# Semaphore counting for the block-accumulate pipeline and the slot convolution loops, shifted so that every loop wait starts from one

A Trainium2 kernel in raw Bass, reviewed for correctness before it was run.

## The reference

~~~python
import numpy as np
import jax
import jax.numpy as jnp
def _softmax(x, axis=-1):
    return jax.nn.softmax(x, axis=axis)
def _gelu(x):
    return jax.nn.gelu(x, approximate=True)
def _silu(x):
    return jax.nn.silu(x)
def _sigmoid(x):
    return jax.nn.sigmoid(x)
def _layernorm(x, axis=-1, eps=1e-05):
    m = jnp.mean(x, axis=axis, keepdims=True)
    v = jnp.var(x, axis=axis, keepdims=True)
    return (x - m) / jnp.sqrt(v + eps)
def _scatter_add(tgt, idx, src, axis=0):
    return tgt.at[idx].add(src)
def _segment_sum(src, seg, n):
    return jax.ops.segment_sum(src, seg, n)
kernel_name = 'mk_prb_d2_jaxref_r8_95a273'
def setup_inputs(seed: int=0):
    np.random.seed(seed)
    _w = jnp.asarray
    def _L0_attn_setup():
        import jax, jax.numpy as jnp
        import numpy as np
        B, T, C = (8, 128, 256)
        def wkv(time_decay, time_first, k, v):
            w = -jnp.exp(time_decay)
            u = time_first
            b, t, c = k.shape
            k_t = jnp.transpose(k, (1, 0, 2))
            v_t = jnp.transpose(v, (1, 0, 2))
            def step(carry, kv):
                p, q, o = carry
                kt, vt = kv
                no = jnp.maximum(o, u + kt)
                A = jnp.exp(o - no)
                Bc = jnp.exp(u + kt - no)
                y = (A * p + Bc * vt) / (A * q + Bc)
                no2 = jnp.maximum(w + o, kt)
                A2 = jnp.exp(w + o - no2)
                B2 = jnp.exp(kt - no2)
                return ((A2 * p + B2 * vt, A2 * q + B2, no2), y)
            init = (jnp.zeros((b, c), k.dtype), jnp.zeros((b, c), k.dtype), jnp.full((b, c), -1e+38, k.dtype))
            _, y = jax.lax.scan(step, init, (k_t, v_t))
            return jnp.transpose(y, (1, 0, 2))
        key = jax.random.key(seed)
        k1, k2, k3, k4, k5 = jax.random.split(key, 5)
        x = jax.random.normal(k1, (B, T, C), dtype=jnp.float32)
        W_rvk = jax.random.normal(k2, (3 * C, C), dtype=jnp.float32) / np.sqrt(C).astype(np.float32)
        W_out = jax.random.normal(k3, (C, C), dtype=jnp.float32) / np.sqrt(C).astype(np.float32)
        time_decay = jax.random.normal(k4, (C,), dtype=jnp.float32) * 0.1
        time_first = jax.random.normal(k5, (C,), dtype=jnp.float32) * 0.1
        return {'x': x, 'W_rvk': W_rvk, 'W_out': W_out, 'time_decay': time_decay, 'time_first': time_first}
    _L0_attn_in = _L0_attn_setup()
    def _L0_ffn_setup():
        import jax, jax.numpy as jnp
        import numpy as np
        D_MODEL = 256
        D_FF = 1024
        N_EXPERTS = 4
        B, S = (2, 256)
        key = jax.random.key(seed)
        ks = jax.random.split(key, 6)
        scale = 0.02
        return {'hidden_states': jax.random.normal(ks[0], (B, S, D_MODEL), dtype=jnp.float32), 'Wr': jax.random.normal(ks[1], (D_MODEL, N_EXPERTS), dtype=jnp.float32) * scale, 'br': jnp.zeros((N_EXPERTS,), dtype=jnp.float32), 'Wg': jax.random.normal(ks[2], (N_EXPERTS, D_MODEL, D_FF), dtype=jnp.float32) * scale, 'Wu': jax.random.normal(ks[3], (N_EXPERTS, D_MODEL, D_FF), dtype=jnp.float32) * scale, 'Wd': jax.random.normal(ks[4], (N_EXPERTS, D_FF, D_MODEL), dtype=jnp.float32) * scale}
    _L0_ffn_in = _L0_ffn_setup()
    def _L1_attn_setup():
        import jax, jax.numpy as jnp
        import numpy as np
        key = jax.random.key(seed)
        k1, k2, k3, k4 = jax.random.split(key, 4)
        batch, n_channels, t = (4, 256, 256)
        n_blocks, block_size, ks = (128, 64, 16)
        n_block_row = n_channels // block_size
        x = jax.random.normal(k1, (batch, n_channels, t), dtype=jnp.float32)
        block_values = jax.random.normal(k2, (n_blocks, block_size, block_size, ks), dtype=jnp.float32) * 0.05
        cols = jax.random.randint(k3, (n_blocks,), 0, n_block_row, dtype=jnp.int32)
        rows = jax.random.randint(k4, (n_blocks,), 0, n_block_row, dtype=jnp.int32)
        return {'x': x, 'block_values': block_values, 'cols': cols, 'rows': rows}
    _L1_attn_in = _L1_attn_setup()
    def _L1_ffn_setup():
        import jax, jax.numpy as jnp
        import numpy as np
        def ternary_quantize(t, threshold, scale):
            return jnp.where(t > threshold, scale, jnp.where(t < -threshold, -scale, 0.0)).astype(t.dtype)
        key = jax.random.key(seed)
        k1, k2, k3 = jax.random.split(key, 3)
        B, S, D = (4, 512, 256)
        x = jax.random.normal(k1, (B, S, D), dtype=jnp.float32)
        weight = jax.random.normal(k2, (D, D), dtype=jnp.float32) * 0.02
        rram_variation = jax.random.normal(k3, (D, D), dtype=jnp.float32) * 0.05
        return {'x': x, 'weight': weight, 'rram_variation': rram_variation}
    _L1_ffn_in = _L1_ffn_setup()
    _d = {'L0_attn_x': _L0_attn_in['x'], 'L0_attn_W_rvk': _L0_attn_in['W_rvk'], 'L0_attn_W_out': _L0_attn_in['W_out'], 'L0_attn_time_decay': _L0_attn_in['time_decay'], 'L0_attn_time_first': _L0_attn_in['time_first'], 'L0_ffn_Wr': _L0_ffn_in['Wr'], 'L0_ffn_br': _L0_ffn_in['br'], 'L0_ffn_Wg': _L0_ffn_in['Wg'], 'L0_ffn_Wu': _L0_ffn_in['Wu'], 'L0_ffn_Wd': _L0_ffn_in['Wd'], 'L1_attn_block_values': _L1_attn_in['block_values'], 'L1_attn_cols': _L1_attn_in['cols'], 'L1_attn_rows': _L1_attn_in['rows'], 'L1_ffn_weight': _L1_ffn_in['weight'], 'L1_ffn_rram_variation': _L1_ffn_in['rram_variation']}
    _x0 = _d['L0_attn_x']
    _d['L0_attn_x'] = jax.random.normal(jax.random.fold_in(jax.random.key(seed), 1), (2, 1024, 256), dtype=_x0.dtype)
    del _x0
    return _d
def reference(L0_attn_x, L0_attn_W_rvk, L0_attn_W_out, L0_attn_time_decay, L0_attn_time_first, L0_ffn_Wr, L0_ffn_br, L0_ffn_Wg, L0_ffn_Wu, L0_ffn_Wd, L1_attn_block_values, L1_attn_cols, L1_attn_rows, L1_ffn_weight, L1_ffn_rram_variation):
    def _L0_attn_ref(x, W_rvk, W_out, time_decay, time_first):
        import jax, jax.numpy as jnp
        import numpy as np
        B, T, C = (8, 128, 256)
        def wkv(time_decay, time_first, k, v):
            w = -jnp.exp(time_decay)
            u = time_first
            b, t, c = k.shape
            k_t = jnp.transpose(k, (1, 0, 2))
            v_t = jnp.transpose(v, (1, 0, 2))
            def step(carry, kv):
                p, q, o = carry
                kt, vt = kv
                no = jnp.maximum(o, u + kt)
                A = jnp.exp(o - no)
                Bc = jnp.exp(u + kt - no)
                y = (A * p + Bc * vt) / (A * q + Bc)
                no2 = jnp.maximum(w + o, kt)
                A2 = jnp.exp(w + o - no2)
                B2 = jnp.exp(kt - no2)
                return ((A2 * p + B2 * vt, A2 * q + B2, no2), y)
            init = (jnp.zeros((b, c), k.dtype), jnp.zeros((b, c), k.dtype), jnp.full((b, c), -1e+38, k.dtype))
            _, y = jax.lax.scan(step, init, (k_t, v_t))
            return jnp.transpose(y, (1, 0, 2))
        rvk = jnp.einsum('btc,dc->btd', x, W_rvk)
        r, v, k = jnp.split(rvk, 3, axis=-1)
        y = jax.nn.sigmoid(r) * wkv(time_decay, time_first, k, v)
        return jnp.einsum('btc,dc->btd', y, W_out)
    def _L0_ffn_ref(hidden_states, Wr, br, Wg, Wu, Wd):
        import jax, jax.numpy as jnp
        import numpy as np
        D_MODEL = 256
        D_FF = 1024
        N_EXPERTS = 4
        B, S = (2, 256)
        b, s, d = hidden_states.shape
        x = hidden_states.reshape(-1, d)
        logits = x @ Wr + br
        probs = jax.nn.softmax(logits, axis=-1)
        top_w, top_idx = jax.lax.top_k(probs, 1)
        g = jnp.einsum('td,edf->tef', x, Wg)
        u = jnp.einsum('td,edf->tef', x, Wu)
        h = jax.nn.silu(g) * u
        y = jnp.einsum('tef,efd->ted', h, Wd)
        sel = jnp.take_along_axis(y, top_idx[:, :, None], axis=1)[:, 0]
        out = sel * top_w
        return out.reshape(b, s, d)
    def _L1_attn_ref(x, block_values, cols, rows):
        import jax, jax.numpy as jnp
        import numpy as np
        batch, n_channels, t = x.shape
        n_blocks, bs, _, ks = block_values.shape
        n_block_row = -(-n_channels // bs)
        pad = n_block_row * bs - n_channels
        if pad > 0:
            x = jnp.pad(x, ((0, 0), (0, pad), (0, 0)))
        xb = x.reshape(batch, n_block_row, bs, t)
        x_unfold = xb[:, cols].reshape(batch, n_blocks * bs, t)
        W = block_values.reshape(n_blocks * bs, bs, ks)
        o = jax.lax.conv_general_dilated(x_unfold, W, window_strides=(1,), padding=[(ks - 1, 0)], dimension_numbers=('NCH', 'OIH', 'NCH'), feature_group_count=n_blocks)
        o = o.reshape(batch, n_blocks, bs, t)
        y = jnp.zeros((batch, n_block_row, bs, t), o.dtype).at[:, rows].add(o)
        y = y.reshape(batch, n_block_row * bs, t)
        return y[:, :n_channels, :]
    def _L1_ffn_ref(x, weight, rram_variation):
        import jax, jax.numpy as jnp
        import numpy as np
        def ternary_quantize(t, threshold, scale):
            return jnp.where(t > threshold, scale, jnp.where(t < -threshold, -scale, 0.0)).astype(t.dtype)
        TH_X, SC_X = (0.33, 0.5)
        TH_W, SC_W = (0.2, 0.6)
        x_q = ternary_quantize(x, TH_X, SC_X)
        w_q = ternary_quantize(weight, TH_W, SC_W)
        w_rram = w_q + rram_variation
        return jnp.einsum('bsd,od->bso', x_q, w_rram)
    x = L0_attn_x
    xn = _layernorm(x, axis=-1)
    x = x + _L0_attn_ref(xn, L0_attn_W_rvk, L0_attn_W_out, L0_attn_time_decay, L0_attn_time_first) + _L0_ffn_ref(xn, L0_ffn_Wr, L0_ffn_br, L0_ffn_Wg, L0_ffn_Wu, L0_ffn_Wd)
    xn = _layernorm(x, axis=-1)
    x = x + _L1_attn_ref(xn, L1_attn_block_values, L1_attn_cols, L1_attn_rows) + _L1_ffn_ref(xn, L1_ffn_weight, L1_ffn_rram_variation)
    return x
_drawn_inputs = setup_inputs
def setup_inputs(seed=0):
    import zlib
    import numpy as np
    out = dict(_drawn_inputs(seed))
    spreads = {'L0_ffn_br': (0.0, 0.8)}
    factors = {'L0_attn_time_decay': 3.544,
     'L0_attn_time_first': 4.308,
     'L0_ffn_Wr': 5.293,
     'L0_ffn_Wg': 4.446,
     'L0_ffn_Wu': 4.409,
     'L0_ffn_Wd': 4.425}
    for name, (base, spread) in spreads.items():
        noise = np.random.default_rng([zlib.crc32(name.encode()), seed]).standard_normal(out[name].shape)
        drawn = base * np.exp(spread * noise) if base else spread * noise
        out[name] = jnp.asarray(drawn.astype(out[name].dtype))
    for name, factor in factors.items():
        out[name] = (out[name] * factor).astype(out[name].dtype)
    return out
~~~

## The kernel before

This version passed the check below.

Parts that the change does not touch are left out, as marked.

~~~python
from contextlib import ExitStack
import numpy as np
import concourse.bass as bass
from concourse import mybir
F32 = mybir.dt.float32
I32 = mybir.dt.int32
ALU = mybir.AluOpType
ACT = mybir.ActivationFunctionType
AX = mybir.AxisListType
ds = bass.ds
P = 128
BATCH, SEQ, C = 2, 1024, 256
NT = BATCH * SEQ // P
KC = C // P
NE, FF = 4, 1024
KF = FF // P
MT = NT + NE - 1
LOADS = MT + 2
QT = 512
ROUNDS = BATCH * SEQ // QT
NBLK, BS, KS = 128, 64, 16
NROW = SEQ // BS
TAPS = KS // 2
SPAN = C + TAPS
XW = C + KS
SLOTS = 16
BW = KS * BS // 2
RING = 3
TH_X, TH_W, SC_W = 0.33, 0.2, 0.6
EPS = 1e-5
UNIT = 19
RP = 6
# ... lines 33 to 35 left out
def build(nc, x, w_rvk, w_out, decay, first, w_r, b_r, w_g, w_u, w_d, blocks, cols, rows, w_t, rram, out):
    x_v = x.rearrange("(i p) c -> p i c", p=P)
    out_v = out.rearrange("(i p) c -> p i c", p=P)
    slots_x = nc.dram_tensor("slots_x", (LOADS * P, C), F32).ap()
    slots_y = nc.dram_tensor("slots_y", (MT * P, C), F32).ap()
    with ExitStack() as ctx:
        def sb(name, shape, dt=F32):
            return ctx.enter_context(nc.sbuf_tensor(name, shape, dt))
        def bank(name):
            return ctx.enter_context(nc.psum_tensor(name, [P, 512], F32))
        def sem(name):
            return ctx.enter_context(nc.semaphore(name))
# ... lines 48 to 63 left out
        tr = sb("tr", [P, KC, NT * P])
        acc = sb("acc", [P, (SLOTS + 1) * BW])
        x_in = acc[:, 0:NT * C].rearrange("p (i c) -> p i c", i=NT)
        xn = acc[:, NT * C:2 * NT * C].rearrange("p (i c) -> p i c", i=NT)
        accs = acc[:, :].rearrange("p (g w) -> p g w", w=BW)
        ring = sb("ring", [P, RING, BW])
        wk = sb("wk", [P, 6 * QT + 3 * (QT + 1) + 3 * QT])
        kvr = wk[:, 0:6 * QT].rearrange("p (c a t) -> p c a t", c=KC, a=3)
# ... lines 72 to 100 left out
        tiles = sb("tiles", [P, LOADS])
        rows_i = sb("rows_i", [P, NBLK], I32)
        cols_i = sb("cols_i", [P, NBLK], I32)
        rc_i = sb("rc_i", [P, 2], I32)
        slot_i = sb("slot_i", [P, NBLK], I32)
        spill = sb("spill", [P, NBLK])
        srow_i = sb("srow_i", [P, SLOTS], I32)
        scol_i = sb("scol_i", [P, SLOTS], I32)
        pairs_i = sb("pairs_i", [P, 1], I32)
        pos_i = sb("pos_i", [P, NT], I32)
# ... lines 111 to 138 left out
        col_b = b3[:, 384:512]
        sel = opq[:, 0, 0:SLOTS]
        sm = opq[:, 1, 0:16]
        keyc, seenc, firstc, fidx, gid, rowf, colf = (sm[:, n:n + 1] for n in range(7))
        wbuf = h[:, :].rearrange("p (n w) -> p n w", n=2)
        spare = th[:, 0, :]
        shifted = h_t[:, :, :].rearrange("p k n -> p (k n)").rearrange("p (n b c) -> p n b c", n=2, b=BATCH)
        res = ring[:, 0:2, :].rearrange("p n (b c) -> p n b c", b=BATCH)
        pg = [bank("pg0"), bank("pg1")]
        pu = [bank("pu0"), bank("pu1")]
        pt = [bank("pt0"), bank("pt1")]
        py = bank("py")
        pr = bank("pr")
        four = [pg[0], pu[0], pg[1], pu[1]]
        six = four + pt
        dense_bank = pu + [py, pr]
        s_x = [sem(f"s_x{n}") for n in range(4)]
        s_c = sem("s_c")
        s_zf = sem("s_zf")
        s_we = [sem(f"s_we{n}") for n in range(NE)]
        s_wt = sem("s_wt")
        s_k = sem("s_k")
        s_p = sem("s_p")
        s_ve = sem("s_ve")
        s_sd = sem("s_sd")
        s_xn = sem("s_xn")
        s_tp = sem("s_tp")
        s_ta = sem("s_ta")
        s_tv = sem("s_tv")
        s_lg = sem("s_lg")
        s_sub = sem("s_sub")
        s_el = sem("s_el")
        s_oh = sem("s_oh")
        s_cn = sem("s_cn")
        s_pos = sem("s_pos")
        s_fb = sem("s_fb")
        s_gp = sem("s_gp")
        s_gd = sem("s_gd")
        s_gt = sem("s_gt")
        s_cv = sem("s_cv")
        s_sc = sem("s_sc")
        s_sl = sem("s_sl")
        s_bk = [sem(f"s_bk{n}") for n in range(RING)]
        s_ba = sem("s_ba")
        s_xs = sem("s_xs")
        s_xt = sem("s_xt")
        s_xe = sem("s_xe")
        s_gu = sem("s_gu")
        s_th = sem("s_th")
        s_ha = sem("s_ha")
        s_h = sem("s_h")
        s_tr = sem("s_tr")
        s_ht = sem("s_ht")
        s_y = sem("s_y")
        s_ye = sem("s_ye")
        s_ys = [sem("s_ys0"), sem("s_ys1")]
        s_rv = sem("s_rv")
        s_re = sem("s_re")
        s_wk = sem("s_wk")
        s_ex = sem("s_ex")
        s_cu = sem("s_cu")
        s_l1 = sem("s_l1")
        s_gy = [sem(f"s_gy{n}") for n in range(4)]
        s_zz = sem("s_zz")
        s_at = sem("s_at")
        s_e = sem("s_e")
        s_a1 = sem("s_a1")
        s_v1 = sem("s_v1")
        s_q1 = sem("s_q1")
        s_ln = sem("s_ln")
        s_xq = sem("s_xq")
        s_xca = sem("s_xca")
        s_xcv = sem("s_xcv")
        s_w1 = sem("s_w1")
        s_qt = sem("s_qt")
        s_qe = sem("s_qe")
        s_f = sem("s_f")
        s_fa = sem("s_fa")
        s_wb = sem("s_wb")
        s_zp = sem("s_zp")
        s_za = sem("s_za")
        s_sd2 = sem("s_sd2")
        s_sp = sem("s_sp")
        s_sv = sem("s_sv")
        s_sh = sem("s_sh")
        s_fz = sem("s_fz")
        s_o = [sem("s_o0"), sem("s_o1")]
        block = ctx.enter_context(nc.Block())
        N_CONST = 10
        N_SMALL = 9
        def stepper(s):
            count = [0]
            def step(eng, ins):
                ins.then_inc(s, 1)
                count[0] += 1
                eng.wait_ge(s, count[0])
            return step
        ROUND_TILES = 4
        PIECES = [(0, 1), (2, None), (3, 4), (5, None)]
        DONE = [0, 2, 3, 5]
        TAIL = 1 + ROUND_TILES * (ROUNDS - 1)
        PEEL = 2
        @block.sync
        def _(sp):
            for n in range(4):
                sp.dma_start(x_in[:, 4 * n:4 * n + 4, :], x_v[:, 4 * n:4 * n + 4, :]).then_inc(s_x[n], 16)
            sp.wait_ge(s_k, 1)
            sp.dma_start(slots_x.rearrange("(i p) c -> p i c", p=P),
                         zero.unsqueeze(1).to_broadcast([P, LOADS, C])).then_inc(s_zf, 16)
            for e in range(NE):
                sp.dma_start(wg[:, e], w_g[e].rearrange("(k p) f -> p k f", p=P)).then_inc(s_we[e], 16)
                sp.dma_start(wu[:, e], w_u[e].rearrange("(k p) f -> p k f", p=P)).then_inc(s_we[e], 16)
                sp.dma_start(wd[:, e], w_d[e].rearrange("(k p) c -> p k c", p=P)).then_inc(s_we[e], 16)
                if e:
                    sp.wait_ge(s_we[e - 1], 48)
                    sp.sem_inc(s_wt, 1)
            sp.wait_ge(s_we[NE - 1], 48)
            sp.sem_inc(s_wt, 1)
            for n in range(RING):
                sp.dma_start(ring[:, n, :], blocks[n]).then_inc(s_bk[n], 16)
            full = NBLK // RING
            def refill(n, slot):
                sp.wait_ge(s_ba, n - RING + 1)
                sp.dma_start(ring[:, slot, :], blocks[ds(n, 1)].rearrange("a p w -> p (a w)"))\
                    .then_inc(s_bk[slot], 16)
            with sp.Fori(1, full) as i:
                for n in range(RING):
                    refill(RING * i + n, n)
            for n in range(full * RING, NBLK):
                refill(n, n % RING)
            sp.wait_ge(s_wk, UNIT * 2 * ROUNDS)
            sp.dma_start(wout_sb, w_out.rearrange("(k p) c -> p k c", p=P)).then_inc(s_l1, 16)
            sp.dma_start(x1, x_v).then_inc(s_l1, 16)
            sp.dma_start(wt_sb, w_t.rearrange("(k p) c -> p k c", p=P)).then_inc(s_l1, 16)
            sp.dma_start(rr_sb, rram.rearrange("(k p) c -> p k c", p=P)).then_inc(s_l1, 16)
            sp.wait_ge(s_cv, 1)
            many = sp.value_load(pairs_i[0:1, 0:1], min_val=0, max_val=NBLK)
            with sp.If(many > SLOTS):
                sp.wait_ge(s_zp, SLOTS)
                sp.wait_ge(s_ht, 2 * MT)
                with sp.Fori(0, NBLK) as n:
                    sp.wait_ge(s_sp, n)
                    sp.dma_start(spare, blocks[ds(n, 1)].rearrange("a p w -> p (a w)")).then_inc(s_sd2, 16)
            for jj in range(NROW // 2):
                sp.wait_ge(s_fz, 3 * jj + 4)
                sp.dma_start(out_v[:, jj:NT:NROW // 2, :], res[:, jj % 2]).then_inc(s_o[jj % 2], 16)
            for n in range(2):
                sp.wait_ge(s_o[n], 16 * (NROW // 4))
        @block.gpsimd
        def _(g):
            step = stepper(s_k)
            step(g, g.memset(zero, 0.0))
            step(g, g.memset(ones[:, :], 1.0))
            step(g, g.memset(ident[:, :], 0.0))
            step(g, g.affine_select(out=ident[:, :], in_=ident[:, :], compare_op=ALU.not_equal, fill=1.0,
                                    base=0, pattern=[[-1, P]], channel_multiplier=1))
            step(g, g.affine_select(out=before[:, :], in_=ones[:, :], compare_op=ALU.is_gt, fill=0.0,
                                    base=0, pattern=[[1, P]], channel_multiplier=-1))
            step(g, g.affine_select(out=after, in_=ones[:, :], compare_op=ALU.is_gt, fill=0.0,
                                    base=0, pattern=[[-1, P]], channel_multiplier=1))
            step(g, g.iota(iota, pattern=[[1, P]], base=0, channel_multiplier=0,
                           allow_small_or_imprecise_dtypes=True))
            step(g, g.iota(iota_r, pattern=[[-1, P]], base=P, channel_multiplier=0,
                           allow_small_or_imprecise_dtypes=True))
            step(g, g.iota(starts[:, :], pattern=[[P, NT]], base=0, channel_multiplier=0,
                           allow_small_or_imprecise_dtypes=True))
            step(g, g.iota(tiles[:, :], pattern=[[1, LOADS]], base=0, channel_multiplier=0,
                           allow_small_or_imprecise_dtypes=True))
            g.wait_ge(s_pos, 1)
            g.wait_ge(s_xn, NT)
            g.wait_ge(s_zf, 16)
            for i in range(NT):
                g.indirect_dma_start(out=slots_x, out_offset=bass.IndirectOffsetOnAxis(ap=pos_i[:, i:i + 1], axis=0),
                                     in_=xn[:, i, :], in_offset=None).then_inc(s_sc, 16)
            g.wait_ge(s_sc, 16 * NT)
            g.wait_ge(s_tp, NT // 2)
            g.memset(acc[:, :], 0.0).then_inc(s_sl, 1)
            g.wait_ge(s_sl, 1)
            g.wait_ge(s_cv, 1)
            def add_block(n, place, turn):
                slot = g.value_load(slot_i[0:1, ds(n, 1)], min_val=0, max_val=SLOTS)
                g.wait_ge(s_bk[place], 16 * turn)
                g.wait_ge(s_ba, n)
                a = accs[:, ds(slot, 1), :].rearrange("p a w -> p (a w)")
                g.tensor_tensor(a, a, ring[:, place, :], ALU.add).then_inc(s_ba, 1)
            with g.Fori(0, NBLK // RING) as i:
                for n in range(RING):
                    add_block(RING * i + n, n, i + 1)
            for n in range(NBLK // RING * RING, NBLK):
                add_block(n, n % RING, n // RING + 1)
            for n in range(2):
                g.wait_ge(s_ys[n], 16 * ((MT + 1 - n) // 2))
            for i in range(NT):
                g.indirect_dma_start(out=yg[:, i, :], out_offset=None, in_=slots_y,
                                     in_offset=bass.IndirectOffsetOnAxis(ap=pos_i[:, i:i + 1], axis=0))\
                    .then_inc(s_gy[i // 4], 16)
            g.memset(xc[:, :, :, 0:KS], 0.0).then_inc(s_zz, 1)
            g.memset(z, 0.0).then_inc(s_zz, 1)
        @block.scalar
        def _(a):
            a.dma_start(wrvk_sb[:, :, :], w_rvk.rearrange("(k p) c -> p k c", p=P)).then_inc(s_c, 16)
            a.dma_start(wr_sb[:, :, :], w_r.rearrange("(k p) e -> p k e", p=P)).then_inc(s_c, 16)
            a.dma_start(br_sb[:, :], b_r.partition_broadcast(P)).then_inc(s_c, 16)
            a.dma_start(dec[:, :], decay).then_inc(s_c, 16)
            a.dma_start(uv[:, :], first).then_inc(s_c, 16)
            a.dma_start(rows_i[:, :], rows.partition_broadcast(P)).then_inc(s_c, 16)
            a.dma_start(cols_i[:, :], cols.partition_broadcast(P)).then_inc(s_c, 16)
            a.dma_start(rc_i[:, 0:1], rows.unsqueeze(1)).then_inc(s_c, 16)
            a.dma_start(rc_i[:, 1:2], cols.unsqueeze(1)).then_inc(s_c, 16)
            a.wait_ge(s_ve, 1)
            a.activation(ve[:, :], ve[:, :], ACT.Sqrt).then_inc(s_sd, 1)
            for n in range(0, NT // 2, 2):
                a.wait_ge(s_tp, n + 1)
                a.activation(tr[:, :, col_of(2 * n):col_of(2 * n) + 2 * P].rearrange("p k (t n) -> p k t n", t=2),
                             four[n % 4][:, :].rearrange("p (t k n) -> p k t n", t=2, k=KC), ACT.Copy)\
                    .then_inc(s_ta, 1)
            a.wait_ge(s_c, 16 * N_SMALL)
            a.activation(wv[:, :], dec[:, :], ACT.Exp).then_inc(s_cu, 1)
            def piece(j, p, src):
# ... lines 358 to 372 left out
            def load_slot_tile(s):
                a.dma_start(xs[:, :], slots_x[ds(s * P, P), :]).then_inc(s_xs, 16)
            def slot_tile_out(s, par):
                a.wait_ge(s_xt, s + 1)
# ... lines 377 to 386 left out
            def y_out(s, par, reuse):
# ... lines 388 to 390 left out
                a.wait_ge(s_ye, s + 1)
                a.dma_start(slots_y[ds(s * P, P), :], y_sb[:, par, :]).then_inc(s_ys[par], 16)
            def tile(s, par, slot2=None, slot3=None, unit=None, first_tile=False, stored=None):
                tanh(s, 0)
# ... lines 395 to 430 left out
                            piece(it + 1, p, pr)
                        slots.append(place)
                    unit = None
                    if jj == 0:
                        def unit(it=it):
                            exps(it * 2 + 1, 1)
                    if jj == 2:
                        def unit(it=it):
                            exps(it * 2 + 2, 0)
                    tile(s, par, slots[0], slots[1], unit, stored=n_before * 16)
            for s in range(TAIL, TAIL + PEEL):
                tile(s, s % 2, unit=(lambda: exps(2 * ROUNDS - 1, 1)) if s == TAIL else None,
                     stored=((s - 1) // 2) * 16)
            with a.Fori(0, (MT - TAIL - PEEL) // 2) as it:
                for jj in range(2):
                    s = it * 2 + (TAIL + PEEL + jj)
                    tile(s, (TAIL + PEEL + jj) % 2, stored=(it + (TAIL + PEEL + jj - 1) // 2) * 16)
            half_t(MT - 1, 1)
            y_out(MT - 1, (MT - 1) % 2, ((MT - 1) // 2) * 16)
            for m in range(4):
                a.wait_ge(s_v1, m + 1)
                a.activation(ve[:, 4 * m:4 * m + 4], ve[:, 4 * m:4 * m + 4], ACT.Sqrt).then_inc(s_q1, 1)
                for i in range(4 * m, 4 * m + 4):
                    b, r = i // 8, 2 * (i % 8)
                    a.wait_ge(s_ln, i + 1)
                    if i == 0:
                        a.wait_ge(s_zz, 1)
                    a.activation(xc[64:128, b, r, KS - 2:KS - 2 + C], xln[0:64, i % 4, :], ACT.Copy).then_inc(s_xca, 1)
                    a.activation(xc[0:64, b, r + 1, KS - 1:KS - 1 + C], xln[64:128, i % 4, :], ACT.Copy)\
                        .then_inc(s_xca, 1)
                    a.wait_ge(s_qt, i + 1)
                    a.activation(tr[:, :, col_of(i):col_of(i) + P],
                                 pt[i % 2][:, 0:KC * P].rearrange("p (k n) -> p k n", k=KC), ACT.Copy).then_inc(s_qe, 1)
            with a.Fori(0, SLOTS // 2) as it:
                for n in range(2):
                    s = it * 2 + n
                    a.wait_ge(s_ba, NBLK)
                    a.wait_ge(s_zp, it * 2)
                    a.activation(wbuf[:, n, :], accs[:, ds(s, 1), :].rearrange("p a w -> p (a w)"), ACT.Copy)\
                        .then_inc(s_wb, 1)
            a.wait_ge(s_za, SLOTS)
            a.wait_ge(s_fz, 1)
            for jj in range(NROW // 2):
                if jj >= 2:
                    a.wait_ge(s_fz, 3 * (jj - 1) + 1)
                a.activation(shifted[0:64, jj % 2], z[64:128, 2 * jj, :, TAPS:TAPS + C], ACT.Copy).then_inc(s_sh, 1)
                a.activation(shifted[64:128, jj % 2], z[0:64, 2 * jj + 1, :, 0:C], ACT.Copy).then_inc(s_sh, 1)
        @block.tensor
        def _(t):
            t.wait_ge(s_k, N_CONST)
            for n in range(NT // 2):
                t.wait_ge(s_xn, 2 * n + 2)
                if n >= 4:
                    if n % 2 == 0:
                        t.wait_ge(s_ta, (n - 4) // 2 + 1)
                    else:
                        t.wait_ge(s_tv, (n - 5) // 2 + 1)
                for tt in range(2):
                    for k in range(KC):
                        q = (tt * KC + k) * P
                        mm = t.transpose(four[n % 4][:, q:q + P], xn[:, 2 * n + tt, k * P:(k + 1) * P], ident[:, :])
                mm.then_inc(s_tp, 1)
            t.wait_ge(s_ta, NT // 4)
            t.wait_ge(s_tv, NT // 4)
            t.wait_ge(s_c, 16 * N_SMALL)
            for i in range(NT):
                for k in range(KC):
                    mm = t.matmul(pr[:, NE * i:NE * i + NE], tr[:, k, col_of(i):col_of(i) + P], wr_sb[:, k, :],
                                  start=(k == 0), stop=(k == KC - 1))
            mm.then_inc(s_lg, 1)
            def piece(j, p, dst):
                c, kind = p // 3, p % 3
                w0 = (2 - kind) * C + c * P
                for k in range(KC):
                    mm = t.matmul(dst[:, :], wrvk_sb[:, k, w0:w0 + P], tr[:, k, ds(j * QT, QT)],
                                  start=(k == 0), stop=(k == KC - 1))
                mm.then_inc(s_rv, 1)
# ... lines 508 to 517 left out
            t.matmul(pr[:, 0:P], ones[:, :], gid_d, start=True, stop=True)
            t.matmul(pr[:, 128:128 + SLOTS], row_b, sel, start=True, stop=True)
            t.matmul(pr[:, 144:144 + SLOTS], col_b, sel, start=True, stop=True)
            t.matmul(pr[:, 160:161], first_b, ones[:, 0:1], start=True, stop=True).then_inc(s_gt, 1)
            def gate_up(s, par, f, e):
                for dst, w in ((pg[f], wg), (pu[f], wu)):
                    for k in range(KC):
                        mm = t.matmul(dst[:, :], xs_t[:, par, k, :],
                                      w[:, ds(e, 1), k, 512 * f:512 * f + 512].rearrange("p a f -> p (a f)"),
                                      start=(k == 0), stop=(k == KC - 1))
                mm.then_inc(s_gu, 1)
# ... lines 529 to 539 left out
            def down(s):
                e = t.value_load(eid_i[0:1, ds(s, 1)], min_val=0, max_val=NE - 1)
                t.wait_ge(s_ht, 2 * s + 2)
                t.wait_ge(s_ye, s)
                for k in range(KF):
                    mm = t.matmul(py[:, 0:C], h_t[:, k, :], wd[:, ds(e, 1), k, :].rearrange("p a c -> p (a c)"),
                                  start=(k == 0), stop=(k == KF - 1))
                mm.then_inc(s_y, 1)
            def tile(s, par, pieces_before, slot2=None, slot3=None, first_tile=False):
                e = t.value_load(eid_i[0:1, ds(s, 1)], min_val=0, max_val=NE - 1)
                t.wait_ge(s_wt, e + 1)
                t.wait_ge(s_xe, s + 1)
# ... lines 552 to 603 left out
                mm.then_inc(s_at, 1)
            def dense(i):
                t.wait_ge(s_qe, i + 1)
                if i >= 4:
                    t.wait_ge(s_fa, i - 3)
                for k in range(KC):
                    mm = t.matmul(dense_bank[i % 4][:, 0:C], tr[:, k, col_of(i):col_of(i) + P], wt_sb[:, k, :],
                                  start=(k == 0), stop=(k == KC - 1))
                mm.then_inc(s_f, 1)
            for i in range(4):
                attend(i)
            t.wait_ge(s_w1, 1)
            for i in range(NT):
                t.wait_ge(s_xq, i + 1)
                if i >= 2:
                    t.wait_ge(s_qe, i - 1)
                for k in range(KC):
                    mm = t.transpose(pt[i % 2][:, k * P:(k + 1) * P], xq[:, i % 4, k * P:(k + 1) * P], ident[:, :])
                mm.then_inc(s_qt, 1)
                if i:
                    dense(i - 1)
                if i + 4 < NT:
                    attend(i + 4)
            dense(NT - 1)
            t.wait_ge(s_xca, 2 * NT)
            t.wait_ge(s_xcv, 2 * NT)
            t.wait_ge(s_fa, NT)
            t.wait_ge(s_a1, NT)
            pz = [(pg[0], pg[1]), (pu[0], pu[1])]
            def conv(w, c, banks):
                for b in range(BATCH):
                    for j in range(TAPS // 2):
                        mm = t.matmul(banks[b][:, 0:SPAN], w[:, j * P:(j + 1) * P],
                                      xc[:, b, ds(c, 1), 2 * j:2 * j + SPAN].rearrange("p a u -> p (a u)"),
                                      start=(j == 0), stop=(j == TAPS // 2 - 1))
                return mm
            with t.Fori(0, SLOTS // 2) as it:
                for n in range(2):
                    s = it * 2 + n
                    c = t.value_load(scol_i[0:1, ds(s, 1)], min_val=0, max_val=NROW - 1)
                    t.wait_ge(s_wb, s + 1)
                    t.wait_ge(s_za, it * 2)
                    conv(wbuf[:, n, :], c, pz[n]).then_inc(s_zp, 1)
            many = t.value_load(pairs_i[0:1, 0:1], min_val=0, max_val=NBLK)
            with t.If(many > SLOTS):
                with t.Fori(0, NBLK) as n:
                    c = t.value_load(cols_i[0:1, ds(n, 1)], min_val=0, max_val=NROW - 1)
                    t.wait_ge(s_sd2, n * 16 + 16)
                    t.wait_ge(s_sv, n)
                    t.wait_ge(s_za, SLOTS)
                    conv(spare, c, pz[0]).then_inc(s_sp, 1)
        @block.vector
        def _(v):
            step = stepper(s_p)
            v.wait_ge(s_k, N_CONST)
            for n in range(4):
                v.wait_ge(s_x[n], 16)
                for i in range(4 * n, 4 * n + 4):
                    ins = v.bn_stats(stats[:, i, :], x_in[:, i, :])
            step(v, ins)
            for i in range(NT):
                ins = v.bn_aggr(mv[:, i, :], stats[:, i, :])
            step(v, ins)
            v.tensor_scalar(ve[:, :], mv[:, :, 1], EPS, None, ALU.add).then_inc(s_ve, 1)
            v.wait_ge(s_sd, 1)
            step(v, v.reciprocal(rstd[:, :], ve[:, :]))
            for i in range(NT):
                v.tensor_scalar(xn[:, i, :], x_in[:, i, :], mv[:, i, 0:1], rstd[:, i:i + 1], ALU.subtract, ALU.mult)\
                    .then_inc(s_xn, 1)
            for n in range(1, NT // 2, 2):
                v.wait_ge(s_tp, n + 1)
                v.tensor_copy(tr[:, :, col_of(2 * n):col_of(2 * n) + 2 * P].rearrange("p k (t n) -> p k t n", t=2),
                              four[n % 4][:, :].rearrange("p (t k n) -> p k t n", t=2, k=KC)).then_inc(s_tv, 1)
            v.wait_ge(s_c, 16 * N_SMALL)
            v.wait_ge(s_lg, 1)
            step(v, v.tensor_tensor(lg, pr[:, 0:64].rearrange("p (i e) -> p i e", e=NE),
                                    br_sb[:, :].unsqueeze(1).to_broadcast([P, NT, NE]), ALU.add))
            step(v, v.tensor_reduce(mx, lg, AX.X, ALU.max))
            v.tensor_tensor(lg, lg, mx.unsqueeze(2).to_broadcast([P, NT, NE]), ALU.subtract).then_inc(s_sub, 1)
            v.wait_ge(s_sub, 1)
            step(v, v.tensor_scalar(eq, lg, 0.0, None, ALU.is_ge))
            step(v, v.tensor_copy(oh[:, :, 0], eq[:, :, 0]))
            step(v, v.tensor_copy(seen, eq[:, :, 0]))
            for e in range(1, NE):
                ins = v.tensor_tensor(oh[:, :, e], eq[:, :, e], seen, ALU.is_gt)
                if e < NE - 1:
# ... lines 690 to 737 left out
            step(v, v.tensor_scalar(col_b, ones[:, :], colf, None, ALU.mult))
            v.tensor_scalar(sel, iota[:, 0:SLOTS], gid, firstc, ALU.is_equal, ALU.mult).then_inc(s_gd, 1)
            v.wait_ge(s_gt, 1)
            step(v, v.tensor_scalar(slot_i[:, :], pr[:, 0:P], float(SLOTS), None, ALU.min))
            step(v, v.tensor_scalar(spill[:, :], pr[:, 0:P], float(SLOTS), None, ALU.is_ge))
            step(v, v.tensor_copy(srow_i[:, :], pr[:, 128:128 + SLOTS]))
            step(v, v.tensor_copy(scol_i[:, :], pr[:, 144:144 + SLOTS]))
            v.tensor_copy(pairs_i[:, :], pr[:, 160:161]).then_inc(s_cv, 1)
            step(v, v.memset(carry[:, :, :, 0:1], -1e38))
# ... lines 747 to 749 left out
            def wkv(n, j, c, part_):
# ... lines 751 to 758 left out
                steps = [
                    lambda: v.tensor_copy(opq[:, :, 0:1], carry[:, c, ds(j, 1), :].rearrange("p a q -> p q a")),
                    lambda: v.tensor_tensor_scan(o_new, w_b, kk, opq[:, 0, 0:1], ALU.add, ALU.max),
                    lambda: stt(out=b1, in0=kk, scalar=uv[:, c:c + 1], in1=o_old, op0=ALU.add, op1=ALU.max),
# ... lines 763 to 773 left out
                    lambda: tt_(b2, b2, b1, ALU.add),
                    lambda: v.tensor_copy(carry[:, c, ds(j + 2, 1), :].rearrange("p a q -> p q a"),
                                          opq[:, :, QT:QT + 1]),
                    lambda: v.reciprocal(b2, b2),
                    lambda: stt(out=b3, in0=tt, scalar=1.0, in1=b3, op0=ALU.add, op1=ALU.mult),
                    lambda: stt(out=tr[:, c, ds(j * QT, QT)], in0=b3, scalar=0.5, in1=b2, op0=ALU.mult, op1=ALU.mult),
                ]
                assert len(steps) == UNIT
# ... lines 782 to 804 left out
            PARTS = [((0, 3), (3, 7)), ((7, 13), (13, UNIT))]
# ... lines 806 to 836 left out
                v.wait_ge(s_q1, m + 1)
                step(v, v.reciprocal(rstd[:, 4 * m:4 * m + 4], ve[:, 4 * m:4 * m + 4]))
                if m == 0:
                    v.wait_ge(s_zz, 1)
                for i in range(4 * m, 4 * m + 4):
                    b, r = i // 8, 2 * (i % 8)
                    if i >= 4:
                        v.wait_ge(s_xca, 2 * (i - 3))
                        v.wait_ge(s_qt, i - 3)
                    v.tensor_scalar(xln[:, i % 4, :], x1[:, i, :], mv[:, i, 0:1], rstd[:, i:i + 1],
                                    ALU.subtract, ALU.mult).then_inc(s_ln, 1)
                    v.wait_ge(s_ln, i + 1)
                    step(v, v.tensor_scalar(xq[:, i % 4, :], xln[:, i % 4, :], TH_X, None, ALU.is_gt))
                    v.scalar_tensor_tensor(out=xq[:, i % 4, :], in0=xln[:, i % 4, :], scalar=-TH_X,
                                           in1=xq[:, i % 4, :], op0=ALU.is_lt, op1=ALU.subtract).then_inc(s_xq, 1)
                    v.tensor_copy(xc[0:64, b, r, KS - 1:KS - 1 + C], xln[0:64, i % 4, :]).then_inc(s_xcv, 1)
                    v.tensor_copy(xc[64:128, b, r + 1, KS - 2:KS - 2 + C], xln[64:128, i % 4, :]).then_inc(s_xcv, 1)
                if m:
                    for i in range(4 * m - 4, 4 * m):
                        v.wait_ge(s_f, i + 1)
                        v.tensor_tensor(x1[:, i, :], x1[:, i, :], dense_bank[i % 4][:, 0:C], ALU.add).then_inc(s_fa, 1)
            for i in range(NT - 4, NT):
                v.wait_ge(s_f, i + 1)
                v.tensor_tensor(x1[:, i, :], x1[:, i, :], dense_bank[i % 4][:, 0:C], ALU.add).then_inc(s_fa, 1)
            v.wait_ge(s_zz, 2)
            def add_row(r, par, mask, s_done, before_):
                zr = z[:, ds(r, 1), :, :].rearrange("p a b s -> p (a b) s")
                v.wait_ge(s_done, before_)
                for b in range(BATCH):
                    src = (pg if par == 0 else pu)[b][:, 0:SPAN]
                    if mask is None:
                        ins = v.tensor_tensor(zr[:, b, :], zr[:, b, :], src, ALU.add)
                    else:
                        ins = v.scalar_tensor_tensor(out=zr[:, b, :], in0=src, scalar=mask, in1=zr[:, b, :],
                                                     op0=ALU.mult, op1=ALU.add)
                ins.then_inc(s_done, 1)
            with v.Fori(0, SLOTS // 2) as it:
                for n in range(2):
                    s = it * 2 + n
                    r = v.value_load(srow_i[0:1, ds(s, 1)], min_val=0, max_val=NROW - 1)
                    v.wait_ge(s_zp, s + 1)
                    add_row(r, n, None, s_za, s)
            many = v.value_load(pairs_i[0:1, 0:1], min_val=0, max_val=NBLK)
            with v.If(many > SLOTS):
                v.wait_ge(s_za, SLOTS)
                with v.Fori(0, NBLK) as n:
                    r = v.value_load(rows_i[0:1, ds(n, 1)], min_val=0, max_val=NROW - 1)
                    v.wait_ge(s_sp, n + 1)
                    add_row(r, 0, spill[:, ds(n, 1)], s_sv, n)
                v.wait_ge(s_sv, NBLK)
            v.wait_ge(s_za, SLOTS)
            v.wait_ge(s_ba, NBLK)
            v.wait_ge(s_fa, NT)
            v.memset(ve[:, 0:1], 0.0).then_inc(s_fz, 1)
            for jj in range(NROW // 2):
                v.wait_ge(s_sh, 2 * jj + 2)
                if jj >= 2:
                    v.wait_ge(s_o[jj % 2], 16 * (jj // 2))
                v.tensor_tensor(res[0:64, jj % 2], z[0:64, 2 * jj, :, 0:C], shifted[0:64, jj % 2], ALU.add)\
                    .then_inc(s_fz, 1)
                v.tensor_tensor(res[64:128, jj % 2], z[64:128, 2 * jj + 1, :, TAPS:TAPS + C],
                                shifted[64:128, jj % 2], ALU.add).then_inc(s_fz, 1)
                v.wait_ge(s_fz, 3 * jj + 3)
                v.tensor_tensor(res[:, jj % 2], res[:, jj % 2], x1[:, jj:NT:NROW // 2, :], ALU.add)\
                    .then_inc(s_fz, 1)
def kernel(**inputs):
    import concourse.bacc as bacc
    from concourse.bass_utils import run_bass_kernel_spmd
    a = {k: np.asarray(v) for k, v in inputs.items()}
    def chunks(v):
        return v.reshape(KC, P).T
    blk = a["L1_attn_block_values"].reshape(NBLK, BS, BS, 2, TAPS // 2, 2)
    arrays = {
        "x": a["L0_attn_x"].reshape(BATCH * SEQ, C),
        "w_rvk": a["L0_attn_W_rvk"].T,
        "w_out": a["L0_attn_W_out"].T,
        "decay": chunks(a["L0_attn_time_decay"]),
        "first": chunks(a["L0_attn_time_first"]),
        "w_r": a["L0_ffn_Wr"],
        "b_r": a["L0_ffn_br"],
        "w_g": a["L0_ffn_Wg"],
        "w_u": a["L0_ffn_Wu"],
        "w_d": a["L0_ffn_Wd"],
        "blocks": blk.transpose(0, 5, 2, 4, 3, 1).reshape(NBLK, P, BW),
        "cols": a["L1_attn_cols"],
        "rows": a["L1_attn_rows"],
        "w_t": a["L1_ffn_weight"].T,
        "rram": a["L1_ffn_rram_variation"].T,
# ... lines 925 to 927 left out
    args = {k: nc.dram_tensor(k, v.shape, mybir.dt.from_np(v.dtype), kind="ExternalInput").ap()
            for k, v in arrays.items()}
    out = nc.dram_tensor("out", (BATCH * SEQ, C), F32, kind="ExternalOutput").ap()
# ... lines 931 to 934 left out
~~~

## The change

The change gives four hand-off semaphores, `s_zp`, `s_za`, `s_sp` and `s_sv`, one opening increment from the engine that owns them, and raises every wait on them by one. No wait in the convolution loops, or in the spill path behind `If(many > SLOTS)`, is then for the value zero. For the block accumulator, the clear of `acc` now counts as the first increment of `s_ba`, which replaces the separate semaphore `s_sl`. The data flow, the buffers and the order of work stay as they were.

~~~diff
--- before.py
+++ after.py
@@ -176,9 +176,8 @@
         s_gd = sem("s_gd")
         s_gt = sem("s_gt")
         s_cv = sem("s_cv")
         s_sc = sem("s_sc")
-        s_sl = sem("s_sl")
         s_bk = [sem(f"s_bk{n}") for n in range(RING)]
         s_ba = sem("s_ba")
         s_xs = sem("s_xs")
         s_xt = sem("s_xt")
@@ -257,9 +256,9 @@
             for n in range(RING):
                 sp.dma_start(ring[:, n, :], blocks[n]).then_inc(s_bk[n], 16)
             full = NBLK // RING
             def refill(n, slot):
-                sp.wait_ge(s_ba, n - RING + 1)
+                sp.wait_ge(s_ba, n - RING + 2)
                 sp.dma_start(ring[:, slot, :], blocks[ds(n, 1)].rearrange("a p w -> p (a w)"))\
                     .then_inc(s_bk[slot], 16)
             with sp.Fori(1, full) as i:
                 for n in range(RING):
@@ -273,12 +272,12 @@
             sp.dma_start(rr_sb, rram.rearrange("(k p) c -> p k c", p=P)).then_inc(s_l1, 16)
             sp.wait_ge(s_cv, 1)
             many = sp.value_load(pairs_i[0:1, 0:1], min_val=0, max_val=NBLK)
             with sp.If(many > SLOTS):
-                sp.wait_ge(s_zp, SLOTS)
+                sp.wait_ge(s_zp, SLOTS + 1)
                 sp.wait_ge(s_ht, 2 * MT)
                 with sp.Fori(0, NBLK) as n:
-                    sp.wait_ge(s_sp, n)
+                    sp.wait_ge(s_sp, n + 1)
                     sp.dma_start(spare, blocks[ds(n, 1)].rearrange("a p w -> p (a w)")).then_inc(s_sd2, 16)
             for jj in range(NROW // 2):
                 sp.wait_ge(s_fz, 3 * jj + 4)
                 sp.dma_start(out_v[:, jj:NT:NROW // 2, :], res[:, jj % 2]).then_inc(s_o[jj % 2], 16)
@@ -311,15 +310,14 @@
                 g.indirect_dma_start(out=slots_x, out_offset=bass.IndirectOffsetOnAxis(ap=pos_i[:, i:i + 1], axis=0),
                                      in_=xn[:, i, :], in_offset=None).then_inc(s_sc, 16)
             g.wait_ge(s_sc, 16 * NT)
             g.wait_ge(s_tp, NT // 2)
-            g.memset(acc[:, :], 0.0).then_inc(s_sl, 1)
-            g.wait_ge(s_sl, 1)
+            g.memset(acc[:, :], 0.0).then_inc(s_ba, 1)
             g.wait_ge(s_cv, 1)
             def add_block(n, place, turn):
                 slot = g.value_load(slot_i[0:1, ds(n, 1)], min_val=0, max_val=SLOTS)
                 g.wait_ge(s_bk[place], 16 * turn)
-                g.wait_ge(s_ba, n)
+                g.wait_ge(s_ba, n + 1)
                 a = accs[:, ds(slot, 1), :].rearrange("p a w -> p (a w)")
                 g.tensor_tensor(a, a, ring[:, place, :], ALU.add).then_inc(s_ba, 1)
             with g.Fori(0, NBLK // RING) as i:
                 for n in range(RING):
@@ -463,13 +461,13 @@
                                  pt[i % 2][:, 0:KC * P].rearrange("p (k n) -> p k n", k=KC), ACT.Copy).then_inc(s_qe, 1)
             with a.Fori(0, SLOTS // 2) as it:
                 for n in range(2):
                     s = it * 2 + n
-                    a.wait_ge(s_ba, NBLK)
-                    a.wait_ge(s_zp, it * 2)
+                    a.wait_ge(s_ba, NBLK + 1)
+                    a.wait_ge(s_zp, it * 2 + 1)
                     a.activation(wbuf[:, n, :], accs[:, ds(s, 1), :].rearrange("p a w -> p (a w)"), ACT.Copy)\
                         .then_inc(s_wb, 1)
-            a.wait_ge(s_za, SLOTS)
+            a.wait_ge(s_za, SLOTS + 1)
             a.wait_ge(s_fz, 1)
             for jj in range(NROW // 2):
                 if jj >= 2:
                     a.wait_ge(s_fz, 3 * (jj - 1) + 1)
@@ -636,22 +634,24 @@
                         mm = t.matmul(banks[b][:, 0:SPAN], w[:, j * P:(j + 1) * P],
                                       xc[:, b, ds(c, 1), 2 * j:2 * j + SPAN].rearrange("p a u -> p (a u)"),
                                       start=(j == 0), stop=(j == TAPS // 2 - 1))
                 return mm
+            t.sem_inc(s_zp, 1)
             with t.Fori(0, SLOTS // 2) as it:
                 for n in range(2):
                     s = it * 2 + n
                     c = t.value_load(scol_i[0:1, ds(s, 1)], min_val=0, max_val=NROW - 1)
                     t.wait_ge(s_wb, s + 1)
-                    t.wait_ge(s_za, it * 2)
+                    t.wait_ge(s_za, it * 2 + 1)
                     conv(wbuf[:, n, :], c, pz[n]).then_inc(s_zp, 1)
             many = t.value_load(pairs_i[0:1, 0:1], min_val=0, max_val=NBLK)
             with t.If(many > SLOTS):
+                t.sem_inc(s_sp, 1)
                 with t.Fori(0, NBLK) as n:
                     c = t.value_load(cols_i[0:1, ds(n, 1)], min_val=0, max_val=NROW - 1)
                     t.wait_ge(s_sd2, n * 16 + 16)
-                    t.wait_ge(s_sv, n)
-                    t.wait_ge(s_za, SLOTS)
+                    t.wait_ge(s_sv, n + 1)
+                    t.wait_ge(s_za, SLOTS + 1)
                     conv(spare, c, pz[0]).then_inc(s_sp, 1)
         @block.vector
         def _(v):
             step = stepper(s_p)
@@ -869,24 +869,26 @@
                     else:
                         ins = v.scalar_tensor_tensor(out=zr[:, b, :], in0=src, scalar=mask, in1=zr[:, b, :],
                                                      op0=ALU.mult, op1=ALU.add)
                 ins.then_inc(s_done, 1)
+            v.sem_inc(s_za, 1)
             with v.Fori(0, SLOTS // 2) as it:
                 for n in range(2):
                     s = it * 2 + n
                     r = v.value_load(srow_i[0:1, ds(s, 1)], min_val=0, max_val=NROW - 1)
-                    v.wait_ge(s_zp, s + 1)
-                    add_row(r, n, None, s_za, s)
+                    v.wait_ge(s_zp, s + 2)
+                    add_row(r, n, None, s_za, s + 1)
             many = v.value_load(pairs_i[0:1, 0:1], min_val=0, max_val=NBLK)
             with v.If(many > SLOTS):
-                v.wait_ge(s_za, SLOTS)
+                v.wait_ge(s_za, SLOTS + 1)
+                v.sem_inc(s_sv, 1)
                 with v.Fori(0, NBLK) as n:
                     r = v.value_load(rows_i[0:1, ds(n, 1)], min_val=0, max_val=NROW - 1)
-                    v.wait_ge(s_sp, n + 1)
-                    add_row(r, 0, spill[:, ds(n, 1)], s_sv, n)
-                v.wait_ge(s_sv, NBLK)
-            v.wait_ge(s_za, SLOTS)
-            v.wait_ge(s_ba, NBLK)
+                    v.wait_ge(s_sp, n + 2)
+                    add_row(r, 0, spill[:, ds(n, 1)], s_sv, n + 1)
+                v.wait_ge(s_sv, NBLK + 1)
+            v.wait_ge(s_za, SLOTS + 1)
+            v.wait_ge(s_ba, NBLK + 1)
             v.wait_ge(s_fa, NT)
             v.memset(ve[:, 0:1], 0.0).then_inc(s_fz, 1)
             for jj in range(NROW // 2):
                 v.wait_ge(s_sh, 2 * jj + 2)
~~~

## The check

The check is the build for the chip, then a run in the instruction-level simulator with its race detector on. The run must end, and the outputs must be finite and agree with the reference within bounds. The ways it can end:

A. it passes
B. a data race: two accesses to the same memory (SBUF, PSUM or DRAM) that nothing orders, a PSUM bank conflict among them
C. a semaphore race: a wait that different increments can meet, or an increment or clear that is not ordered with a wait and can change what the wait sees
D. deadlock or hang: instructions wait on each other for ever, whether the build finds the cycle, the simulator stops, or the run times out
E. NaN or inf turns up in an output or on the way
F. wrong values: finite, but they differ from the reference by more than the check allows
G. a read of memory that was never written or still holds another tile's data, or an access out of bounds
H. the build refuses the kernel: no space, an operand or instruction that the hardware rules do not allow, or a check of the builder such as low-precision accumulation
I. the chip stops the program with an error

## The review, before the run

**`s_ba` (acc clear, block adds, ring refill).** The clear is now `g.memset(acc[:, :], 0.0).then_inc(s_ba, 1)`, and the stand-alone wait on `s_sl` is gone.
- `add_block` waits `s_ba >= n + 1`. At n = 0 that is 1, which only the memset can supply, so the first add still follows the clear. Block n leaves the count at n + 2.
- Between the memset and that wait stand only the `s_cv` wait, the load of `slot_i` and the `s_bk` wait. None of them touches `acc`.
- `refill(n)` needs block n − 3 finished, which is count n − 1. `n - RING + 2` is n − 1. The first refill (n = 3) waits for 2, and the last (n = 127) waits for 126.
- The total is 1 + 128 = 129. The scalar and vector engines both wait `NBLK + 1`.
- Only GpSimd increments `s_ba`, and it waits on its own count before each add, so its increments are in order.

**`s_zp` (convolution finished).** `t.sem_inc(s_zp, 1)` precedes the loop and each of the 16 convs adds one, for a total of 17.
- Scalar waits `it * 2 + 1` before rewriting `wbuf[:, n, :]`. At it = 1 that is 3, so convs 0 and 1 have both read `wbuf`.
- Vector waits `s + 2`, so conv s is done. At s = 15 that is 17.
- The opening increment comes from the sequencer and the later ones from matmuls. Conv 0 waits `s_wb >= 1`, which scalar raises only after seeing `s_zp >= 1`, so the two kinds cannot change places.

**`s_za` (row added).** `v.sem_inc(s_za, 1)` follows `v.wait_ge(s_zz, 2)`. `add_row` waits `s + 1` and raises the count to s + 2.
- Tensor waits `it * 2 + 1`. At it = 1 that is 3, so rows 0 and 1 are out of `pg` and `pu` before those banks are rewritten.
- The sequencer increment may fire before earlier vector work completes. Tensor separately waits `s_fa >= NT` and `s_a1 >= NT`, so the banks used earlier do not depend on it.
- The end value 17 matches each `SLOTS + 1`.

**New cycle through the opening increments.** Scalar's first `wbuf` copy now waits for tensor's increment. Tensor reaches it after `s_xca`, `s_xcv`, `s_fa` and `s_a1`.
- Scalar raises `s_xca` in its earlier loop. The visible `s_xcv` and `s_fa` increments are earlier vector work, and that work needs earlier scalar, tensor and GpSimd work, not the convs.
- Tensor's first conv needs `s_za >= 1`. Vector raises it with no wait on the convs, only on `s_zz`, which GpSimd reaches by way of the blocks, the slot stores and the gathers. No cycle forms.

**Spill path.**
- Sync waits `s_sp >= n + 1`. At n = 0 tensor's increment inside its own `If` meets it. At n = 1 conv 0 must have read `spare`.
- Tensor waits `s_sv >= n + 1`, and vector starts `s_sv` at 1 inside its own `If`.
- Vector waits `s_sp >= n + 2` and ends at `NBLK + 1`. These counts agree.
- `cols` and `rows` are drawn from 256 / 64 = 4 values, so at most 16 distinct pairs arise. `many > SLOTS` is false and the path does not run under these inputs.

**Build.** One semaphore fewer is allocated. `sem_inc` is already used on sync (`sp.sem_inc(s_wt, 1)`). The wait expressions differ from the old ones only by a constant.

**Layouts, dtypes, initialisation, numerics.** No operand, address or arithmetic operation changes. `acc` and `z` are still cleared before use.

**Least trust.** The mixed use of `sem_inc` and `then_inc` on `s_zp` and `s_za` deserves the least trust. An unshifted wait on one of the biased semaphores, or a leftover `s_sl`, in the omitted lines would also do harm. Those regions are mostly the expert tiles, wkv and attend, which have no visible reason to use these semaphores.

Chances: A 91%, B 1.5%, C 3%, D 2%, E 0.3%, F 0.5%, G 0.3%, H 1.2%, I 0.2%.

Forecast: A

## The result

The version passed the check.

## Which parts matter

Each of these was run through the same check:

- the change without its part at lines 321 to 471 (from `g.wait_ge(s_ba, n)`) of the kernel before: failed with a data race ("RaceCondition: Single-core race (core 0) / READ(acc) without proper synchronization with prior op WRITE(acc) which is Pool instruction #32, but this READ is only synchronized with Pool instructions through #15. / Prior Instruction I-249 :  PL Memset wait:S[s_tp]>=8 out=[dt.float32@acc_set:[[8704, 128], [1, 8704]]] mode=Const constant=0  update:S[s_ba]++1")

## Why

**The clear of `acc` and the first add.** The old code waited on `s_sl` right after the memset. The new code has `g.memset(acc[:, :], 0.0).then_inc(s_ba, 1)`, and the order comes from `g.wait_ge(s_ba, n + 1)` in `add_block`. At n = 0 that is 1, and only the memset can supply it.

The run with a part left out decides this place. It kept the memset's increment but restored the old waits from `g.wait_ge(s_ba, n)` through the scalar loop. At n = 0 the wait is then for zero and orders nothing.

The checker reported a READ of `acc` not synchronised with the Pool Memset that carries `S[s_ba]++1`. The message does not name the reader. The scalar copies of `accs` would still have waited for `s_ba` to reach 128, well past the memset, so the add at n = 0 is the reader that fits. On that reading, program order on GpSimd was not accepted as ordering.

**The other waits on `s_ba`.** The memset and 128 adds total 129.
- The final readers wait `NBLK + 1`, which needs every add. With `NBLK` they could start with the last add unfinished.
- Refill n needs block n − 3 done, which is count n − 1, and `n - RING + 2` is that number. The old `n - RING + 1` would let a DMA overwrite a `ring` slot that the add is still reading.

Slips in these waits alone: not run.

**`s_zp` and `s_za`.** Each gets one opening increment and sixteen more.
- Vector's `v.wait_ge(s_zp, s + 2)` is met only after conv s. Left at `s + 1`, the opening increment alone would meet it at s = 0, and the bank could be read before conv 0 wrote it.
- Tensor's `t.wait_ge(s_za, it * 2 + 1)` is 3 at it = 1, so rows 0 and 1 have been read. Left at `it * 2`, row 1 could still be reading `pu` when the conv at n = 1 rewrites it.

Both slips: not run.

**Start of the loops.** In code order, scalar waits `a.wait_ge(s_zp, it * 2 + 1)` before its `s_wb` increment. Tensor issues `t.sem_inc(s_zp, 1)` before the loop, and inside the loop waits `t.wait_ge(s_wb, s + 1)` before the conv's `s_zp` increment. Scalar's first wait is therefore met by the opening increment. Without it, scalar would wait for conv 0 and tensor for scalar's first copy, a deadlock (not run).

On vector, `v.sem_inc(s_za, 1)` follows `v.wait_ge(s_zz, 2)` and needs no conv, so tensor's first `s_za` wait can be met.

**Order among increments.** Conv 0 follows `s_wb`, which scalar raises only after `s_zp` reached 1. `add_row` waits `s_za` at `s + 1` before raising it. So the opening increment comes first on both semaphores.

**What is not settled.** The part left out also held scalar's waits on `s_ba`, `s_zp` and `s_za`. The one error printed for that run names the memset, so it shows nothing about them. In the spill path the new counts on `s_sp` and `s_sv` agree on reading. However, `rows` and `cols` each take 4 values, at most 16 pairs, so `many > SLOTS` should be false and that path should not have run.

## On a chip

No run on a chip is shown. The PSUM page of the Trainium skill says that a semaphore operation on the sequencer can fire before earlier engine work completes, so the opening `sem_inc` calls by themselves certify no earlier work beyond what their engine had already waited for. By the code, tensor's bank reuse rests on `s_fa`, `s_a1` and the engine-attached increments instead.

## The review in hindsight

The forecast was right. The deciding step was the first one: "At n = 0 that is 1, which only the memset can supply, so the first add still follows the clear." The run with the old waits of that part restored fits that dependence, with the memset named as the unordered write and the reader inferred.

The counts for `s_zp` and `s_za`, and the argument that conv 0 cannot overtake the opening increment, close the place named for least trust by lines of code. No run tests that place on its own. The review also rightly set the spill path aside by counting the possible pairs, so its agreeing counts remain a reading. No real flaw shows.

## What to carry to other kernels

When a semaphore gains an opening increment, or an earlier instruction's completion is folded into its count, raise every wait on it by the same amount and recount on every engine, including the final totals. A loop wait that is zero on its first trip orders nothing on that trip. In the run above the checker then reported a race, by the reading given here between a memset and a later add that the same block issues. An opening increment must also be reachable without anything that waits for it, so trace what its engine waits for before reaching it.
